# Layer-0 edge aggregation: semaphore hand-off between the vector engine's one-hot/spread tiles and the tensor engine's accumulating matmuls

A Trainium2 kernel in raw Bass, reviewed for correctness before it was run.

## The reference

~~~python
import numpy as np
import jax
import jax.numpy as jnp
def _softmax(x, axis=-1):
    return jax.nn.softmax(x, axis=axis)
def _gelu(x):
    return jax.nn.gelu(x, approximate=True)
def _silu(x):
    return jax.nn.silu(x)
def _sigmoid(x):
    return jax.nn.sigmoid(x)
def _layernorm(x, axis=-1, eps=1e-05):
    m = jnp.mean(x, axis=axis, keepdims=True)
    v = jnp.var(x, axis=axis, keepdims=True)
    return (x - m) / jnp.sqrt(v + eps)
def _scatter_add(tgt, idx, src, axis=0):
    return tgt.at[idx].add(src)
def _segment_sum(src, seg, n):
    return jax.ops.segment_sum(src, seg, n)
kernel_name = 'mk_gnn_preln_d4_gnn_r8_92187a'
def setup_inputs(seed: int=0):
    np.random.seed(seed)
    _w = jnp.asarray
    def _rec_inputs():
        import jax
        import jax.numpy as jnp
        _gk = jax.random.key(seed)
        x = -0.000202 + 1 * jax.random.normal(jax.random.fold_in(_gk, 1), (6250, 64), jnp.float32)
        _s = jax.random.randint(jax.random.fold_in(_gk, 2), (100000,), 0, 6250, jnp.int32)
        _d = jax.random.randint(jax.random.fold_in(_gk, 3), (100000,), 0, 6250, jnp.int32)
        _loop = jnp.arange(6250, dtype=jnp.int32)
        src = jnp.concatenate([_s, _d, _loop])
        dst = jnp.concatenate([_d, _s, _loop])
        _o = jnp.argsort(dst, stable=True)
        src = src[_o]
        dst = dst[_o]
        edge_attr_48 = 5.93493e-05 + 1.00006 * jax.random.normal(jax.random.fold_in(_gk, 12), (206250, 48), jnp.float32)
        edge_type_3 = jax.random.randint(jax.random.fold_in(_gk, 14), (206250,), 0, 3, jnp.int32)
        return (x, src, dst, edge_attr_48, edge_type_3)
    x, src, dst, edge_attr_48, edge_type_3 = _rec_inputs()
    def _L0_gnn_setup():
        import jax, jax.numpy as jnp
        import numpy as np
        N_NODES = 12500
        N_EDGES = 200000
        NODE_IN = 64
        EDGE_OUT = 48
        HIDDEN = 256
        NODE_OUT = 64
        def scatter_mean(src, index, dim_size):
            s = jax.ops.segment_sum(src, index, num_segments=dim_size)
            cnt = jax.ops.segment_sum(jnp.ones((src.shape[0],), src.dtype), index, num_segments=dim_size)
            return s / jnp.maximum(cnt, 1.0)[:, None]
        key = jax.random.key(seed)
        ks = jax.random.split(key, 8)
        x = jax.random.normal(ks[0], (N_NODES, NODE_IN), dtype=jnp.float32)
        edge_index = jax.random.randint(ks[1], (2, N_EDGES), 0, N_NODES, dtype=jnp.int64)
        edge_attr = jax.random.normal(ks[2], (N_EDGES, EDGE_OUT), dtype=jnp.float32)
        u = jax.random.normal(ks[3], (1, 16), dtype=jnp.float32)
        batch = jnp.zeros((N_NODES,), dtype=jnp.int64)
        fan1 = NODE_IN + EDGE_OUT
        W1 = jax.random.uniform(ks[4], (fan1, HIDDEN), minval=-1.0, maxval=1.0) / np.sqrt(fan1)
        b1 = jax.random.uniform(ks[5], (HIDDEN,), minval=-1.0, maxval=1.0) / np.sqrt(fan1)
        W2 = jax.random.uniform(ks[6], (HIDDEN, NODE_OUT), minval=-1.0, maxval=1.0) / np.sqrt(HIDDEN)
        b2 = jax.random.uniform(ks[7], (NODE_OUT,), minval=-1.0, maxval=1.0) / np.sqrt(HIDDEN)
        return {'x': x, 'edge_index': edge_index, 'edge_attr': edge_attr, 'u': u, 'batch': batch, 'W1': W1, 'b1': b1, 'W2': W2, 'b2': b2}
    _L0_gnn_all = _L0_gnn_setup()
    _L0_gnn_in = {k: v for k, v in _L0_gnn_all.items() if k in ('u', 'W1', 'b1', 'W2', 'b2')}
    del _L0_gnn_all
    def _L1_gnn_setup():
        import jax, jax.numpy as jnp
        import numpy as np
        N_NODES = 12500
        key = jax.random.key(seed)
        k1, k2, k3 = jax.random.split(key, 3)
        x = jax.random.normal(k1, (N_NODES, 64), dtype=jnp.float32)
        edge_index = jax.random.randint(k2, (2, 156250), 0, N_NODES, dtype=jnp.int64)
        W = jax.random.normal(k3, (128, 64), dtype=jnp.float32) * (1.0 / np.sqrt(128.0))
        b = jnp.zeros((64,), dtype=jnp.float32)
        return {'x': x, 'edge_index': edge_index, 'W': W, 'b': b}
    _L1_gnn_all = _L1_gnn_setup()
    _L1_gnn_in = {k: v for k, v in _L1_gnn_all.items() if k in ('W', 'b')}
    del _L1_gnn_all
    def _L2_gnn_setup():
        import jax, jax.numpy as jnp
        import numpy as np
        N, E, D, H = (6250, 62500, 64, 8)
        LN_EPS = 1e-05
        SM_EPS = 1e-16
        SLOPE = 0.2
        def layer_norm(x, g, b):
            mu = jnp.mean(x, axis=-1, keepdims=True)
            var = jnp.mean((x - mu) ** 2, axis=-1, keepdims=True)
            return (x - mu) * jax.lax.rsqrt(var + LN_EPS) * g + b
        key = jax.random.key(seed)
        ks = jax.random.split(key, 12)
        glorot = lambda k, shape: jax.random.normal(k, shape, jnp.float32) * np.sqrt(2.0 / (shape[0] + shape[-1]))
        return {'x': jax.random.normal(ks[0], (N, D), jnp.float32), 'edge_index': jax.random.randint(ks[1], (2, E), 0, N, jnp.int64), 'W_att': glorot(ks[2], (D, H * D)), 'att_src': glorot(ks[3], (H, D)), 'att_dst': glorot(ks[4], (H, D)), 'bias_att': jnp.zeros((D,), jnp.float32), 'W1': glorot(ks[5], (D, 2 * D)), 'b1': jnp.zeros((2 * D,), jnp.float32), 'W2': glorot(ks[6], (2 * D, D)), 'b2': jnp.zeros((D,), jnp.float32), 'ln1_g': jnp.ones((D,), jnp.float32), 'ln1_b': jnp.zeros((D,), jnp.float32), 'ln2_g': jnp.ones((D,), jnp.float32), 'ln2_b': jnp.zeros((D,), jnp.float32)}
    _L2_gnn_all = _L2_gnn_setup()
    _L2_gnn_in = {k: v for k, v in _L2_gnn_all.items() if k in ('W_att', 'att_src', 'att_dst', 'bias_att', 'W1', 'b1', 'W2', 'b2', 'ln1_g', 'ln1_b', 'ln2_g', 'ln2_b')}
    del _L2_gnn_all
    def _L3_gnn_setup():
        import jax, jax.numpy as jnp
        import numpy as np
        N_NODES = 12500
        N_EDGES = 125000
        IN_DIM = 64
        OUT_DIM = 64
        NUM_REL = 3
        key = jax.random.key(seed)
        ks = jax.random.split(key, 6)
        x = jax.random.normal(ks[0], (N_NODES, IN_DIM), dtype=jnp.float32)
        edge_index = jax.random.randint(ks[1], (2, N_EDGES), 0, N_NODES, dtype=jnp.int64)
        edge_type = jax.random.randint(ks[2], (N_EDGES,), 0, NUM_REL, dtype=jnp.int64)
        scale = 1.0 / np.sqrt(IN_DIM)
        W_rel = jax.random.uniform(ks[3], (NUM_REL, OUT_DIM, IN_DIM), dtype=jnp.float32, minval=-scale, maxval=scale)
        W_self = jax.random.uniform(ks[4], (OUT_DIM, IN_DIM), dtype=jnp.float32, minval=-scale, maxval=scale)
        b_self = jax.random.uniform(ks[5], (OUT_DIM,), dtype=jnp.float32, minval=-scale, maxval=scale)
        return {'x': x, 'edge_index': edge_index, 'edge_type': edge_type, 'W_rel': W_rel, 'W_self': W_self, 'b_self': b_self}
    _L3_gnn_all = _L3_gnn_setup()
    _L3_gnn_in = {k: v for k, v in _L3_gnn_all.items() if k in ('W_rel', 'W_self', 'b_self')}
    del _L3_gnn_all
    return {'x': x, 'src': src, 'dst': dst, 'edge_attr_48': edge_attr_48, 'edge_type_3': edge_type_3, 'L0_gnn_u': _L0_gnn_in['u'], 'L0_gnn_W1': _L0_gnn_in['W1'], 'L0_gnn_b1': _L0_gnn_in['b1'], 'L0_gnn_W2': _L0_gnn_in['W2'], 'L0_gnn_b2': _L0_gnn_in['b2'], 'L1_gnn_W': _L1_gnn_in['W'], 'L1_gnn_b': _L1_gnn_in['b'], 'L2_gnn_W_att': _L2_gnn_in['W_att'], 'L2_gnn_att_src': _L2_gnn_in['att_src'], 'L2_gnn_att_dst': _L2_gnn_in['att_dst'], 'L2_gnn_bias_att': _L2_gnn_in['bias_att'], 'L2_gnn_W1': _L2_gnn_in['W1'], 'L2_gnn_b1': _L2_gnn_in['b1'], 'L2_gnn_W2': _L2_gnn_in['W2'], 'L2_gnn_b2': _L2_gnn_in['b2'], 'L2_gnn_ln1_g': _L2_gnn_in['ln1_g'], 'L2_gnn_ln1_b': _L2_gnn_in['ln1_b'], 'L2_gnn_ln2_g': _L2_gnn_in['ln2_g'], 'L2_gnn_ln2_b': _L2_gnn_in['ln2_b'], 'L3_gnn_W_rel': _L3_gnn_in['W_rel'], 'L3_gnn_W_self': _L3_gnn_in['W_self'], 'L3_gnn_b_self': _L3_gnn_in['b_self']}
def reference(x, src, dst, edge_attr_48, edge_type_3, L0_gnn_u, L0_gnn_W1, L0_gnn_b1, L0_gnn_W2, L0_gnn_b2, L1_gnn_W, L1_gnn_b, L2_gnn_W_att, L2_gnn_att_src, L2_gnn_att_dst, L2_gnn_bias_att, L2_gnn_W1, L2_gnn_b1, L2_gnn_W2, L2_gnn_b2, L2_gnn_ln1_g, L2_gnn_ln1_b, L2_gnn_ln2_g, L2_gnn_ln2_b, L3_gnn_W_rel, L3_gnn_W_self, L3_gnn_b_self):
    import jax
    import jax.numpy as jnp
    def _L0_gnn_ref(x, edge_index, edge_attr, u, batch, W1, b1, W2, b2):
        import jax, jax.numpy as jnp
        import numpy as np
        N_NODES = 12500
        N_EDGES = 200000
        NODE_IN = 64
        EDGE_OUT = 48
        HIDDEN = 256
        NODE_OUT = 64
        def scatter_mean(src, index, dim_size):
            s = jax.ops.segment_sum(src, index, num_segments=dim_size)
            cnt = jax.ops.segment_sum(jnp.ones((src.shape[0],), src.dtype), index, num_segments=dim_size)
            return s / jnp.maximum(cnt, 1.0)[:, None]
        edge_attr_agg = scatter_mean(edge_attr, edge_index[0], x.shape[0])
        combined = jnp.concatenate([x, edge_attr_agg], axis=1)
        h = jax.nn.relu(combined @ W1 + b1)
        return h @ W2 + b2
    def _L1_gnn_ref(x, edge_index, W, b):
        import jax, jax.numpy as jnp
        import numpy as np
        N_NODES = 12500
        n = x.shape[0]
        row, col = (edge_index[0], edge_index[1])
        neigh = jax.ops.segment_sum(x[row], col, num_segments=n)
        count = jax.ops.segment_sum(jnp.ones_like(col, dtype=x.dtype), col, num_segments=n)
        count = jnp.where(count == 0, jnp.asarray(1.0, x.dtype), count)
        neigh = neigh / count[:, None]
        x_aggr = jnp.concatenate([x, neigh], axis=-1)
        out = x_aggr @ W + b
        return jax.nn.relu(out)
    def _L2_gnn_ref(x, edge_index, W_att, att_src, att_dst, bias_att, W1, b1, W2, b2, ln1_g, ln1_b, ln2_g, ln2_b):
        import jax, jax.numpy as jnp
        import numpy as np
        N, E, D, H = (6250, 62500, 64, 8)
        LN_EPS = 1e-05
        SM_EPS = 1e-16
        SLOPE = 0.2
        def layer_norm(x, g, b):
            mu = jnp.mean(x, axis=-1, keepdims=True)
            var = jnp.mean((x - mu) ** 2, axis=-1, keepdims=True)
            return (x - mu) * jax.lax.rsqrt(var + LN_EPS) * g + b
        n = x.shape[0]
        h = (x @ W_att).reshape(n, H, D)
        a_src = jnp.einsum('nhc,hc->nh', h, att_src)
        a_dst = jnp.einsum('nhc,hc->nh', h, att_dst)
        loops = jnp.arange(n, dtype=edge_index.dtype)
        src = jnp.concatenate([edge_index[0], loops])
        dst = jnp.concatenate([edge_index[1], loops])
        e = a_src[src] + a_dst[dst]
        e = jnp.where(e > 0, e, SLOPE * e)
        m = jax.ops.segment_max(e, dst, num_segments=n)
        e = jnp.exp(e - m[dst])
        s = jax.ops.segment_sum(e, dst, num_segments=n)
        alpha = e / (s[dst] + SM_EPS)
        msg = alpha[:, :, None] * h[src]
        out = jax.ops.segment_sum(msg, dst, num_segments=n)
        att_out = out.mean(axis=1) + bias_att
        x1 = layer_norm(att_out + x, ln1_g, ln1_b)
        ff = jax.nn.relu(x1 @ W1 + b1) @ W2 + b2
        return layer_norm(ff + x1, ln2_g, ln2_b)
    def _L3_gnn_ref(x, edge_index, edge_type, W_rel, W_self, b_self):
        import jax, jax.numpy as jnp
        import numpy as np
        N_NODES = 12500
        N_EDGES = 125000
        IN_DIM = 64
        OUT_DIM = 64
        NUM_REL = 3
        out = x @ W_self.T + b_self
        src = x[edge_index[0]]
        msg = jnp.zeros((src.shape[0], W_rel.shape[1]), dtype=x.dtype)
        for r in range(W_rel.shape[0]):
            msg = msg + jnp.where((edge_type == r)[:, None], src @ W_rel[r].T, 0.0)
        out = out.at[edge_index[1]].add(msg)
        return jax.nn.relu(out)
    edge_index = jnp.stack([src, dst])
    batch0 = jnp.zeros((6250,), jnp.int32)
    h = jnp.maximum(_layernorm(x, axis=-1), 0.0)
    x = x + _L0_gnn_ref(h, edge_index, edge_attr_48, L0_gnn_u, batch0, L0_gnn_W1, L0_gnn_b1, L0_gnn_W2, L0_gnn_b2)
    h = jnp.maximum(_layernorm(x, axis=-1), 0.0)
    x = x + _L1_gnn_ref(h, edge_index, L1_gnn_W, L1_gnn_b)
    h = jnp.maximum(_layernorm(x, axis=-1), 0.0)
    x = x + _L2_gnn_ref(h, edge_index, L2_gnn_W_att, L2_gnn_att_src, L2_gnn_att_dst, L2_gnn_bias_att, L2_gnn_W1, L2_gnn_b1, L2_gnn_W2, L2_gnn_b2, L2_gnn_ln1_g, L2_gnn_ln1_b, L2_gnn_ln2_g, L2_gnn_ln2_b)
    h = jnp.maximum(_layernorm(x, axis=-1), 0.0)
    x = x + _L3_gnn_ref(h, edge_index, edge_type_3, L3_gnn_W_rel, L3_gnn_W_self, L3_gnn_b_self)
    return x
_drawn_inputs = setup_inputs
def setup_inputs(seed=0):
    import zlib
    import numpy as np
    out = dict(_drawn_inputs(seed))
    spreads = {'L1_gnn_b': (0.0, 0.1),
     'L2_gnn_bias_att': (0.0, 0.1),
     'L2_gnn_b1': (0.0, 0.331),
     'L2_gnn_b2': (0.0, 0.1),
     'L2_gnn_ln1_g': (1.0, 0.2),
     'L2_gnn_ln1_b': (0.0, 0.1),
     'L2_gnn_ln2_g': (1.0, 0.2),
     'L2_gnn_ln2_b': (0.0, 0.1)}
    factors = {'edge_attr_48': 3.158,
     'L2_gnn_att_src': 8.0,
     'L2_gnn_att_dst': 8.0,
     'L3_gnn_b_self': 3.989}
    for name, (base, spread) in spreads.items():
        noise = np.random.default_rng([zlib.crc32(name.encode()), seed]).standard_normal(out[name].shape)
        drawn = base * np.exp(spread * noise) if base else spread * noise
        out[name] = jnp.asarray(drawn.astype(out[name].dtype))
    for name, factor in factors.items():
        out[name] = (out[name] * factor).astype(out[name].dtype)
    return out
~~~

## The kernel before

This version failed with a data race:

~~~text
RaceCondition: Single-core race (core 0)
WRITE(part) without proper synchronization with prior op READ(part) which is PE instruction #74, but this WRITE is only synchronized with PE instructions through #37.
Prior Instruction I-336 :  PE Matmult out=[dt.float32@banks_set:[[4096, 128], [1, 490]]] in=[dt.bfloat16@part_set+980:[[6272, 128], [1, 490]], dt.bfloat16@part_set+2940:[[6272, 128], [1, 128]]] start_tensor_calc=False stop_tensor_calc=False tile_size=(128, 128) tile_position=(0, 0) 
Current Instruction I-914 : DVE TensorTensor wait:S[l0_z_added]>=R[DVE_tmp_911] out=[dt.bfloat16@part_set+2940:[[6272, 128], [1, 640]]] in=[dt.float32@banks_set+3584:[[4096, 128], [0, 5], [1, 128]], dt.float32@src_digits0_set:[[36, 128], [1, 5], [0, 128]]] op=AluOpType.is_equal 
~~~

Parts that the change does not touch are left out, as marked.

~~~python
import concourse.bass as bass
from concourse import mybir
from contextlib import ExitStack
f32, i32, bf16 = mybir.dt.float32, mybir.dt.int32, mybir.dt.bfloat16
ALU = mybir.AluOpType
ACT = mybir.ActivationFunctionType
X = mybir.AxisListType.X
P = 128
D = 64
FE = 48
HEADS = 8
HD = HEADS * D
HALF = 26
NACC = 4
JB = 7
BD = 16
GROUP = 4
QUAD = 8
RING = 6
SPLITS = 3
WORDS = SPLITS * HEADS // 2
ROW = D + 1 + WORDS
KEPT = D + 2
BIG = 1e30
BN = 4
HOTS = 4
HS = 20
NZ = HALF - HS
ZB = 10
LN_EPS = 1e-5
# ... lines 31 to 33 left out
class Chain:
    KINDS = ("c", "hw", "sw") + tuple(f"side{n}{t}" for n in range(4) for t in ("", "hw"))
    UNIT = {k: 1 if k == "c" or k[-1].isdigit() else 16 for k in KINDS}
# ... lines 37 to 39 left out
    def prepare(self):
        used = {s[2] for s in self.steps} | ({"c", "pace"} if self.loops else set())
        self.sem = {k: self.ctx.enter_context(self.nc.semaphore(f"{self.name}_{k}")) for k in sorted(used)}
# ... lines 43 to 102 left out
def build(nc, x, src, dst, edge_attr, edge_type, w0a, b0a, w0b, b0b, w1, b1, watt, att_s, att_d, batt, wf1, bf1, wf2,
          bf2, g1, be1, g2, be2, w3, b3, out):
    N, E = x.shape[0], src.shape[0]
    T = -(-E // (P * 2 * HALF)) * 2 * HALF
    EP = P * T
    J = -(-(N + 1) // (P * JB)) * JB
    NP = P * J
    HI = NP // P
    TF = E // P
    REST = E - TF * P
    DUMP = NP
    TAILE = E - (P - 1) * T
    PN, TAILN = N // J, N - N // J * J
    NB = NP // BD
    NQ = -(-(EP // P + NB) // (QUAD * RING)) * RING
    KP = NQ * QUAD
    KW = -(-KP // P)
    BP = NB // 4
    NH = BD * HEADS
    KW4 = -(-(EP // P + NP // BN) // P)
    KP4 = KW4 * P
    HB = HI * BN
    HP = P // 2
    assert TF == T - 1 and 0 < REST < P and 0 < TAILE <= T and HI <= P and PN == P - 1 and 0 < TAILN < J
    def dram(name, shape, dt=f32):
        return nc.dram_tensor(name, shape, dt).ap()
# ... lines 129 to 149 left out
    with top:
        def sb(name, shape, dt=f32, ctx=top):
            return ctx.enter_context(nc.sbuf_tensor(name, shape, dt))
        def sem(name, into=None):
            if into is None:
                return top.enter_context(nc.semaphore(name))
            into.append(nc.alloc_semaphore(name))
# ... lines 157 to 160 left out
        banks = top.enter_context(nc.psum_tensor("banks", [P, 8, 512], f32))
# ... lines 162 to 182 left out
        def normalise(ch, dst_t, src_t, tmp, relu=True, gain=None, shift=None):
            full = [P, J, D]
            s3, q3 = st[:, :].unsqueeze(2), st2[:, :].unsqueeze(2)
            V = "vector"
# ... lines 187 to 316 left out
        V = "vector"
# ... lines 318 to 335 left out
        GROUPS = [(r, min(r + 4, HS)) for r in range(0, HS, 4)]
        NG = len(GROUPS)
        assert NG % 2 and 2 * HS % NACC == 0 and NZ % 2 == 0
        W0 = FE + 1
        ZA = -(-J // ZB)
        ZW = [min(ZB, J - a * ZB) * W0 for a in range(ZA)]
        HAT = ps[ZA - 1][:, 448:448 + HI]
# ... lines 343 to 394 left out
                                        e.dma_start(cnt_d.rearrange("(a b) -> a b", b=P), hist[0:HI, :])], "hw", 2)
        tail0.add("sync", lambda e, i: [e.dma_start(endf[:, :], end_d.rearrange("(p j) -> p j", j=J)),
                                        e.dma_start(degf[:, :], cnt_d.rearrange("(p j) -> p j", j=J))], "hw", 2)
        def ends(e, i):
            e.tensor_scalar(last_i[:, :], endf[:, :], -1.0, 0.0, ALU.add, ALU.max)
            e.tensor_scalar(rdeg[:, :], degf[:, :], 1.0, None, ALU.max)
            e.tensor_scalar(nonempty[:, :], degf[:, :], 0.0, None, ALU.is_gt)
            e.memset(one8[:, :], 1.0)
            e.memset(ones4[:, :], 1.0)
            e.tensor_reduce(cnt4[0:HI, :], hist[0:HI, :].rearrange("p (b d) -> p b d", d=BN), X, ALU.add)
            return e.tensor_reduce(cnt8[0:HI, :], hist[0:HI, :].rearrange("p (b d) -> p b d", d=BD), X, ALU.add)
        tail0.add(V, ends)
        def over_128(e, i):
            e.tensor_scalar(num4_i[0:HI, :], cnt4[0:HI, :], float(P - 1), None, ALU.add)
            return e.tensor_scalar(num8_i[0:HI, :], cnt8[0:HI, :], float(P - 1), None, ALU.add)
        tail0.add(V, over_128)
        def by_128(e, i):
            e.tensor_scalar(num4_i[0:HI, :], num4_i[0:HI, :], 7, None, ALU.logical_shift_right)
            return e.tensor_scalar(num8_i[0:HI, :], num8_i[0:HI, :], 7, None, ALU.logical_shift_right)
        tail0.add(V, by_128)
        def as_floats(e, i):
            e.tensor_copy(num4[0:HI, :], num4_i[0:HI, :])
            return e.tensor_copy(num8[0:HI, :], num8_i[0:HI, :])
        tail0.add(V, as_floats)
        def at_least_one(e, i):
            e.tensor_scalar(num4[0:HI, :], num4[0:HI, :], 1.0, None, ALU.max)
            return e.tensor_scalar(num8[0:HI, :], num8[0:HI, :], 1.0, None, ALU.max)
        tail0.add(V, at_least_one)
        def padding(e, i):
            e.scalar_tensor_tensor(pad4[0:HI, :], num4[0:HI, :], float(P), cnt4[0:HI, :], ALU.mult, ALU.subtract)
            e.tensor_tensor_scan(thru4[0:HI, :], ones4[0:HI, 0:NC4], num4[0:HI, :], 0.0, ALU.mult, ALU.add)
            e.scalar_tensor_tensor(padf[0:HI, :], num8[0:HI, :], float(P), cnt8[0:HI, :], ALU.mult, ALU.subtract)
            return e.tensor_tensor_scan(pieces[0:HI, :], one8[0:HI, :], num8[0:HI, :], 0.0, ALU.mult, ALU.add)
        tail0.add(V, padding)
        def rows_before(e, i):
            e.matmul(ps[5][0:HI, 0:1], upper[0:HI, 0:HI], pieces[0:HI, HEADS - 1:HEADS], start=True, stop=True)
            return e.matmul(ps[5][0:HI, 1:2], upper[0:HI, 0:HI], thru4[0:HI, NC4 - 1:NC4], start=True, stop=True)
        tail0.add("tensor", rows_before)
        tail0.add(V, lambda e, i: e.tensor_copy(base42[0:HI, :], ps[5][0:HI, 0:2]))
        def add_before(e, i):
            e.tensor_scalar(thru4[0:HI, :], thru4[0:HI, :], base42[0:HI, 1:2], None, ALU.add)
            return e.tensor_scalar(pieces[0:HI, :], pieces[0:HI, :], base42[0:HI, 0:1], None, ALU.add)
        tail0.add(V, add_before)
        def quad_rows(e, i):
            e.reciprocal(rdeg[:, :], rdeg[:, :])
            e.scalar_tensor_tensor(node4[0:HI, :].rearrange("p (b d) -> p b d", d=BN),
                                   bc(thru4[0:HI, :].unsqueeze(2), [HI, NC4, BN]), float(BN),
                                   bc(iota[0:HI, 0:BN].unsqueeze(1), [HI, NC4, BN]), ALU.mult, ALU.add)
            return e.tensor_copy(thru4_i[0:HI, 0, :], thru4[0:HI, :])
        tail0.add(V, quad_rows)
        def quad_digits(e, i):
            e.tensor_scalar(thru4_i[0:HI, 1, :], thru4_i[0:HI, 0, :], 7, None, ALU.logical_shift_right)
            return e.tensor_scalar(thru4_i[0:HI, 2, :], thru4_i[0:HI, 0, :], P - 1, None, ALU.bitwise_and)
        tail0.add(V, quad_digits)
        tail0.add(V, lambda e, i: e.tensor_copy(thru4_f[0:HI, :, :], thru4_i[0:HI, 1:3, :]))
        def quad_hots(e, i):
            e.tensor_tensor(hot_hi[0:HI, 0, :, :], bc(ps[7][0:HI, 0:KW4].unsqueeze(1), [HI, NC4, KW4]),
                            bc(thru4_f[0:HI, 0, :].unsqueeze(2), [HI, NC4, KW4]), ALU.is_equal)
            return e.tensor_tensor(hot_lo[0:HI, :, :], bc(ps[7][0:HI, 0:P].unsqueeze(1), [HI, NC4, P]),
                                   bc(thru4_f[0:HI, 1, :].unsqueeze(2), [HI, NC4, P]), ALU.is_equal)
        tail0.add(V, quad_hots)
        tail0.add(V, lambda e, i: e.tensor_tensor(hot_hi[0:HI, 1, :, :], hot_hi[0:HI, 0, :, :],
                                                  bc(pad4[0:HI, :].unsqueeze(2), [HI, NC4, KW4]), ALU.mult))
        def quad_hist(e, i):
            for n in range(2):
                for c in range(NC4):
                    last = e.matmul(ps[5 + n][0:KW4, 0:P], hot_hi[0:HI, n, c, :], hot_lo[0:HI, c, :],
                                    start=(c == 0), stop=(c == NC4 - 1))
            return last
        tail0.add("tensor", quad_hist)
        def quad_sums(e, i):
            e.tensor_scalar(keep4[0:KW4, :], ps[5][0:KW4, 0:P], -1.0, 1.0, ALU.mult, ALU.add)
            for n in range(2):
                last = e.tensor_tensor_scan(cum4[0:KW4, n, :], ones4[0:KW4, :], ps[5 + n][0:KW4, 0:P], 0.0,
                                            ALU.mult, ALU.add)
            return last
        tail0.add(V, quad_sums)
        tail0.add("tensor", lambda e, i: e.matmul(ps[4][0:KW4, 0:2], upper[0:KW4, 0:KW4], cum4[0:KW4, :, P - 1],
                                                  start=True, stop=True))
        tail0.add(V, lambda e, i: e.tensor_copy(base42[0:KW4, :], ps[4][0:KW4, 0:2]))
        def quad_totals(e, i):
            for n in range(2):
                last = e.tensor_scalar(cum4[0:KW4, n, :], cum4[0:KW4, n, :], base42[0:KW4, n:n + 1], None, ALU.add)
            return last
        tail0.add(V, quad_totals)
        def quad_turn(e, i):
            for n in range(2):
                last = e.transpose(ps[5][:, n * KW4:(n + 1) * KW4], cum4[0:KW4, n, :], ident[0:KW4, 0:KW4])
            return last
        tail0.add("tensor", quad_turn)
        def quad_first(e, i):
            e.tensor_scalar(base4[:, :], ps[5][:, 0:KW4], float(BN), None, ALU.mult)
            e.tensor_scalar(k4[:, :], iota[:, 0:KW4], float(P), part_no[:, 0:1], ALU.mult, ALU.add)
            return e.tensor_copy(skip4[:, :], ps[5][:, KW4:2 * KW4])
        tail0.add(V, quad_first)
        tail0.add(V, lambda e, i: e.scalar_tensor_tensor(skip4[:, :], k4[:, :], float(P), skip4[:, :], ALU.mult,
                                                         ALU.subtract))
        tail0.add(V, lambda e, i: e.tensor_scalar(first4_i[:, :], skip4[:, :], float(EP), None, ALU.min))
        tail0.add("sync", lambda e, i: [e.dma_start(row_d.rearrange("(a b) -> a b", b=P), node4[0:HI, :]),
                                        e.dma_start(keep_d.rearrange("(a b) -> a b", b=P), keep4[0:KW4, :])], "hw", 2)
        tail0.add("sync", lambda e, i: e.dma_start(row4_f[:, :], row_d.rearrange("(p j) -> p j", j=J)), "hw")
        tail0.add(V, lambda e, i: e.tensor_scalar(row4_i[:, :], row4_f[:, :], -float(BN), None, ALU.add))
        normalise(tail0, hs, xs, part)
        tail0.add(V, lambda e, i: e.tensor_copy(both[:, :, 0:D], hs[:, :, :]))
        tail0.prepare()
        with ExitStack() as ctx:
            attr = [sb(f"attr{h}", [P, HALF, FE], f32, ctx) for h in range(2)]
            pack = [sb(f"attr_and_one{h}", [P, HALF, FE + 1], f32, ctx) for h in range(2)]
            val = [sb(f"val{h}", [P, HS, D], f32, ctx) for h in range(2)]
            eq = [sb(f"eq{k}", [P, 4, P], f32, ctx) for k in range(2)]
            sfs = [sb(f"src_tile{h}", [P, HS], f32, ctx) for h in range(2)]
            dups = [sb(f"dups{h}", [P, HS], f32, ctx) for h in range(2)]
            scr = [sb(f"scratch{k}", [P, P], f32, ctx) for k in range(8)]
            tgt = sb("target_f", [P, HS], f32, ctx)
            ohlo = [sb(f"onehot_lo{h}", [P, HALF, P], bf16, ctx) for h in range(2)]
            ohhi = [sb(f"onehot_hi{h}", [P, HALF, HI], bf16, ctx) for h in range(2)]
            dig = [sb(f"src_digits{h}", [P, NZ, ZA + 1], f32, ctx) for h in range(2)]
            LOOPS = T // (2 * HALF)
            room = [part[:, :, :].rearrange("p j f -> p (j f)"), both[:, :, :].rearrange("p j f -> p (j f)")]
            taken = [0, 0]
            def borrow(k, n, dt=f32):
                w = n if dt == f32 or dt == i32 else n // 2
                taken[k] += w
                v = room[k][:, taken[k] - w:taken[k]]
                return v if dt == f32 else v.bitcast(dt)
            spread0 = [[borrow(0, ZB * W0, bf16).rearrange("p (b f) -> p b f", f=W0) for n in range(SPLITS)] for k in range(2)]
            place0 = [borrow(0, ZA * P, bf16).rearrange("p (a c) -> p a c", c=P) for k in range(2)]
            left0 = [borrow(0, NZ * W0).rearrange("p (r f) -> p r f", f=W0) for n in range(2)]
            high0 = [borrow(0, NZ * W0, bf16).rearrange("p (r f) -> p r f", f=W0) for n in range(2)]
            HH = 2 * LOOPS
            digs = borrow(1, (HH + 1) * NZ * (ZA + 1))
            dig_v = digs[:, 0:HH * NZ * (ZA + 1)].rearrange("p (h r c) -> p h r c", r=NZ, c=ZA + 1)
            dig_i = borrow(1, HH * NZ, i32).rearrange("p (h r) -> p h r", r=NZ)
            dig_p, dig_j, dig_a = (borrow(1, HH * NZ).rearrange("p (h r) -> p h r", r=NZ) for n in range(3))
            src_z = src0f[:, 0:T].rearrange("p (h r) -> p h r", r=HALF)[:, :, HS:HALF]
            s_attr = [sem(f"l0_attr{h}") for h in range(2)]
            s_stage, s_psrc, s_eq, s_sum, s_val, s_hot, s_hist, s_dup, s_tgt, s_vfree, s_acc = (
                sem(f"l0_{n}") for n in ("staged", "src_rows", "equal", "summed", "values", "onehots", "hist",
                                         "dup", "targets", "val_free", "pace"))
            s_high, s_left, s_spread, s_z, s_dig, s_digits = (
                sem(f"l0_{n}") for n in ("high_parts", "rests", "spread", "z_added", "digits_staged", "digits"))
            s_add = [sem(f"l0_acc{k}") for k in range(NACC)]
            s_init, s_tail, s_pack = sem("l0_init"), sem("l0_tail"), sem("l0_packed")
            attr_v = edge_attr[0:P * TF, :].rearrange("(p t) f -> p t f", t=TF)
            with nc.Block() as block:
                @block.sync
                def _(e):
                    def load(i, h, last=False):
                        e.wait_ge(s_pack, i * 2 + h + 1)
                        t0 = (i * 2 + h) * HALF
                        if last:
                            e.dma_start(attr[h][:, HALF - 1, :], zero[:, 0:FE]).then_inc(s_tail, 16)
                            e.wait_ge(s_tail, 16)
                            e.dma_start(attr[h][0:REST, HALF - 1, :], edge_attr[P * TF:E, :]).then_inc(s_tail, 16)
                            e.wait_ge(s_tail, 32)
                            e.dma_start(attr[h][:, 0:HALF - 1, :], attr_v[:, t0:TF, :]).then_inc(s_attr[h], 16)
                        else:
                            e.dma_start(attr[h][:, :, :], attr_v[:, bass.ds(t0, HALF), :]).then_inc(s_attr[h], 16)
                    if LOOPS > 1:
                        with e.Fori(0, LOOPS - 1) as i:
                            load(i, 0)
                            load(i, 1)
                    load(LOOPS - 1, 0)
                    load(LOOPS - 1, 1, last=True)
                    tail0.run("sync", e)
                @block.tensor
                def _(e):
                    e.sem_inc(s_sum, 2 * NG + 1)
                    e.sem_inc(s_z, 2)
                    e.sem_inc(s_hist, 1)
                    e.wait_ge(s_init, 1)
                    for a in range(ZA):
                        e.matmul(ps[a][:, :], ident[:, :], zero[:, 0:512], start=True, stop=False)
                    def counts(h):
                        for r in range(HALF):
                            last = e.matmul(HAT, ohlo[h][:, r, :], ohhi[h][:, r, :], start=False, stop=False)
                        last.then_inc(s_hist, 1)
                    with e.Fori(0, LOOPS) as i:
                        for h in range(2):
                            hh = i * 2 + h
                            e.wait_ge(s_stage, hh + 1)
                            def rows(k):
                                lo, hi = GROUPS[k]
                                e.wait_ge(s_eq, hh * NG + k + 2)
                                for r in range(lo, hi):
                                    last = e.transpose(ps[5][:, (r - lo) * P:(r - lo + 1) * P],
                                                       bc(sfs[h][:, r:r + 1], [P, P]), ident[:, :])
                                last.then_inc(s_psrc, 1)
                            def sums(k):
                                lo, hi = GROUPS[k]
                                e.wait_ge(s_eq, hh * NG + k + 3)
                                e.wait_ge(s_val, hh * NG + k + 2)
                                if k == 0:
                                    e.wait_ge(s_pack, hh + 3)
                                for r in range(lo, hi):
                                    o = ps[6][:, (r - lo) * D:(r - lo + 1) * D]
                                    same_src = eq[(h + k) % 2][:, r - lo, :]
                                    last = e.matmul(o[:, 0:FE + 1], same_src, pack[h][:, r, :], start=True, stop=True)
                                last.then_inc(s_sum, 1)
                            def z_add(m):
                                e.wait_ge(s_spread, hh * NZ + m + 1)
                                for a in range(ZA):
                                    for n in range(SPLITS):
                                        last = e.matmul(ps[a][:, 0:ZW[a]], place0[m % 2][:, a, :],
                                                        spread0[m % 2][n].rearrange("p b f -> p (b f)")[:, 0:ZW[a]],
                                                        start=False, stop=False)
                                last.then_inc(s_z, 1)
                            rows(0)
                            for k in range(1, NG):
                                rows(k)
                                sums(k - 1)
                            e.wait_ge(s_hot, hh + 1)
                            counts(1 - h)
                            sums(NG - 1)
                            for m in range(NZ):
                                z_add(m)
                    e.wait_ge(s_hot, HH + 1)
                    counts(1)
                    for a in range(ZA):
                        last = e.matmul(ps[a][:, :], ident[:, :], zero[:, 0:512], start=False, stop=True)
                    last.then_inc(s_hist, 1)
                    tail0.run("tensor", e)
                @block.vector
                def _(e):
                    e.tensor_copy(ps[7][:, 0:P], iota[:, :])
                    e.memset(ohlo[1][:, :, :], 0.0)
                    e.memset(ohhi[1][:, :, :], 0.0)
                    for h in range(2):
                        e.memset(val[h][:, :, FE + 1:D], 0.0)
                        last = e.memset(pack[h][:, :, FE:FE + 1], 1.0)
                    last.then_inc(s_init, 1)
                    e.sem_inc(s_eq, 2)
                    e.sem_inc(s_hot, 1)
                    e.sem_inc(s_left, 2)
                    e.sem_inc(s_spread, 1)
                    e.wait_ge(s_init, 1)
                    e.tensor_scalar(dig_i, src_z, 21400.0, None, ALU.mult).then_inc(s_digits, 1)
                    e.wait_ge(s_digits, 1)
                    e.tensor_scalar(dig_i, dig_i, 20, None, ALU.logical_shift_right).then_inc(s_digits, 1)
                    e.wait_ge(s_digits, 2)
                    e.tensor_copy(dig_p, dig_i).then_inc(s_digits, 1)
                    e.wait_ge(s_digits, 3)
                    e.scalar_tensor_tensor(dig_j, dig_p, -float(J), src_z, ALU.mult, ALU.add).then_inc(s_digits, 1)
                    e.wait_ge(s_digits, 4)
                    e.tensor_scalar(dig_i, dig_j, 6554.0, None, ALU.mult).then_inc(s_digits, 1)
                    e.wait_ge(s_digits, 5)
                    e.tensor_scalar(dig_i, dig_i, 16, None, ALU.logical_shift_right).then_inc(s_digits, 1)
                    e.wait_ge(s_digits, 6)
                    e.tensor_copy(dig_a, dig_i).then_inc(s_digits, 1)
                    e.tensor_scalar(dig_p, dig_p, 1.0, None, ALU.add).then_inc(s_digits, 1)
                    e.wait_ge(s_digits, 8)
                    for a in range(ZA):
                        e.scalar_tensor_tensor(dig_v[:, :, :, a], dig_a, float(a), dig_p, ALU.is_equal, ALU.mult)
                    e.scalar_tensor_tensor(dig_v[:, :, :, ZA], dig_a, -float(ZB), dig_j, ALU.mult, ALU.add)\
                     .then_inc(s_digits, 1)
                    e.wait_ge(s_digits, 9)
                    e.tensor_scalar(dig_v[:, :, :, 0:ZA].rearrange("p h r c -> p (h r) c"),
                                    dig_v[:, :, :, 0:ZA].rearrange("p h r c -> p (h r) c"), -1.0, None, ALU.add)\
                     .then_inc(s_digits, 1)
                    def rest_one(hh, h):
                        e.wait_ge(s_high, 2 * hh + 1)
                        e.tensor_tensor(left0[0], pack[h][:, HS:HALF, :], high0[0], ALU.subtract).then_inc(s_left, 1)
                    def rest_two(hh, h):
                        e.wait_ge(s_high, 2 * hh + 2)
                        e.wait_ge(s_left, 2 * hh + 3)
                        e.tensor_tensor(left0[1], left0[0], high0[1], ALU.subtract).then_inc(s_left, 1)
                    def spread(hh, h, m):
                        if m == 0:
                            e.wait_ge(s_dig, hh + 1)
                            e.wait_ge(s_left, 2 * hh + 4)
                        e.wait_ge(s_z, hh * NZ + m + 1)
                        e.tensor_tensor(place0[m % 2], bc(ps[7][:, 0:P].unsqueeze(1), [P, ZA, P]),
                                        bc(dig[h][:, m, 0:ZA].unsqueeze(2), [P, ZA, P]), ALU.is_equal)
                        for n, t in enumerate((pack[h][:, HS + m, :], left0[0][:, m, :], left0[1][:, m, :])):
                            last = e.scalar_tensor_tensor(spread0[m % 2][n], bc(ps[7][:, 0:ZB].unsqueeze(2), [P, ZB, W0]),
                                                          dig[h][:, m, ZA:ZA + 1], bc(t.unsqueeze(1), [P, ZB, W0]),
                                                          ALU.is_equal, ALU.mult)
                        last.then_inc(s_spread, 1)
                    with e.Fori(0, LOOPS) as i:
                        for h in range(2):
                            hh = i * 2 + h
                            t0 = hh * HALF
                            e.wait_ge(s_stage, hh + 1)
                            for k, (lo, hi) in enumerate(GROUPS):
                                G, n, m = hh * NG + k, hi - lo, (h + k) % 2
                                e.wait_ge(s_psrc, G + 1)
                                e.wait_ge(s_sum, G + 2 * NG)
                                e.wait_ge(s_eq, G + 1)
                                for r in range(lo, hi):
                                    e.scalar_tensor_tensor(scr[4 * m + r - lo][:, :], ps[5][:, (r - lo) * P:(r - lo + 1) * P],
                                                           sfs[h][:, r:r + 1], lower[:, :], ALU.is_equal, ALU.mult,
                                                           accum_out=dups[h][:, r:r + 1])
                                e.tensor_tensor(eq[m][:, 0:n, :], ps[5][:, 0:n * P].rearrange("p (r j) -> p r j", j=P),
                                                bc(sfs[h][:, lo:hi].unsqueeze(2), [P, n, P]), ALU.is_equal)\
                                 .then_inc(s_eq, 1)
                                if k == 1:
                                    rest_one(hh, h)
                                if k == 2:
                                    rest_two(hh, h)
                            e.wait_ge(s_eq, (hh + 1) * NG + 2)
                            e.tensor_scalar(dups[h][:, :], dups[h][:, :], 0.0, None, ALU.is_equal).then_inc(s_dup, 1)
                            e.wait_ge(s_dup, hh * 3 + 1)
                            e.scalar_tensor_tensor(tgt[:, :], sfs[h][:, :], dumprow[:, 0:1], dups[h][:, :],
                                                   ALU.subtract, ALU.mult).then_inc(s_dup, 1)
                            e.wait_ge(s_dup, hh * 3 + 2)
                            e.tensor_scalar(tgt[:, :], tgt[:, :], dumprow[:, 0:1], None, ALU.add).then_inc(s_dup, 1)
                            e.wait_ge(s_dup, hh * 3 + 3)
                            e.wait_ge(s_vfree, hh + 1)
                            e.tensor_copy(idx[h][:, 0:HS], tgt[:, :]).then_inc(s_tgt, 1)
                            for m in range(NZ):
                                spread(hh, h, m)
                            e.wait_ge(s_hist, hh + 1)
                            e.tensor_tensor(ohlo[h][:, :, :], bc(ps[7][:, 0:P].unsqueeze(1), [P, HALF, P]),
                                            bc(dlo[:, bass.ds(t0, HALF)].unsqueeze(2), [P, HALF, P]), ALU.is_equal)
                            e.tensor_tensor(ohhi[h][:, :, :], bc(ps[7][:, 0:HI].unsqueeze(1), [P, HALF, HI]),
                                            bc(dhi[:, bass.ds(t0, HALF)].unsqueeze(2), [P, HALF, HI]),
                                            ALU.is_equal).then_inc(s_hot, 1)
                    e.wait_ge(s_hist, 2 * LOOPS + 3)
                    e.wait_ge(s_z, HH * NZ + 2)
                    e.wait_ge(s_dig, HH + 1)
                    tail0.run("vector", e)
                @block.scalar
                def _(e):
                    e.wait_ge(s_init, 1)
                    e.sem_inc(s_val, 2)
                    e.sem_inc(s_pack, 2)
                    e.copy(sfs[0][:, :], src0f[:, 0:HS]).then_inc(s_stage, 1)
                    def digits_of(hh, h):
                        e.wait_ge(s_spread, hh * NZ + 1)
                        e.copy(dig[1 - h][:, :, :], digs[:, bass.ds((hh + 1) * NZ * (ZA + 1), NZ * (ZA + 1))]
                               .rearrange("p (r c) -> p r c", c=ZA + 1)).then_inc(s_dig, 1)
                    e.wait_ge(s_digits, 10)
                    e.copy(dig[0][:, :, :], digs[:, 0:NZ * (ZA + 1)].rearrange("p (r c) -> p r c", c=ZA + 1)).then_inc(s_dig, 1)
                    with e.Fori(0, LOOPS) as i:
                        for h in range(2):
                            hh = i * 2 + h
                            e.wait_ge(s_tgt, hh + 2)
                            e.copy(sfs[1 - h][:, :], src0f[:, bass.ds((hh + 1) * HALF, HS)]).then_inc(s_stage, 1)
                            e.wait_ge(s_attr[h], (i + 1) * 16)
                            e.copy(pack[h][:, :, 0:FE], attr[h][:, :, :]).then_inc(s_pack, 1)
                            e.wait_ge(s_pack, hh + 3)
                            e.wait_ge(s_left, 2 * hh + 1)
                            e.copy(high0[0], pack[h][:, HS:HALF, :]).then_inc(s_high, 1)
                            e.wait_ge(s_vfree, hh + 1)
                            for k, (lo, hi) in enumerate(GROUPS):
                                n = hi - lo
                                e.wait_ge(s_sum, hh * NG + k + 1 + 2 * NG + 1)
                                e.copy(val[h][:, lo:hi, 0:FE + 1],
                                       ps[6][:, 0:n * D].rearrange("p (u f) -> p u f", f=D)[:, :, 0:FE + 1])\
                                 .then_inc(s_val, 1)
                                if k == 0:
                                    e.wait_ge(s_left, 2 * hh + 3)
                                    e.copy(high0[1], left0[0]).then_inc(s_high, 1)
                                if k == 1:
                                    digits_of(hh, h)
                    tail0.run("scalar", e)
                @block.gpsimd
                def _(e):
                    e.sem_inc(s_vfree, 1)
                    e.sem_inc(s_tgt, 2)
                    for k in range(NACC):
                        e.dma_start(acc_d[k][0:1, :], zero[0:1, 0:D]).then_inc(s_add[k], 16)
                    with e.Fori(0, LOOPS) as i:
                        for h in range(2):
                            hh = i * 2 + h
                            e.wait_ge(s_tgt, hh + 3)
                            e.wait_ge(s_val, (hh + 1) * NG + 2)
                            for r in range(HS):
                                q, k = divmod(h * HS + r, NACC)
                                e.wait_ge(s_add[k], (i * (2 * HS // NACC) + q) * 16 + 16)
                                e.sem_inc(s_acc, 1)
                                e.indirect_dma_start(acc_d[k], bass.IndirectOffsetOnAxis(ap=idx[h][:, r:r + 1], axis=0),
                                                     val[h][:, r, :], None, compute_op=ALU.add).then_inc(s_add[k], 16)
                                if r == NACC - 1:
                                    e.sem_inc(s_vfree, 1)
                    for k in range(NACC):
                        e.wait_ge(s_add[k], 16 * (LOOPS * (2 * HS // NACC) + 1))
        src_w4, dst_w4 = srcs[:, 0:KP4].bitcast(i32), digits[:, 0:KP4].bitcast(i32)
        retired4 = []
        s_win4 = [sem(f"quad_windows{w}", retired4) for w in range(KW4 // 5)]
        with ExitStack() as ctx:
            agg = sb("agg", [P, J, D], f32, ctx)
            w0a_s = sb("w0a", [D + FE, 256], f32, ctx)
            w0b_s = sb("w0b", [P, 2, D], f32, ctx)
            b0a_s = sb("b0a", [P, 2], f32, ctx)
            b0b_s = sb("b0b", [P, D], f32, ctx)
            V = "vector"
            ch = chain("nodes0")
            more = [part] + [sb(f"accumulator{k}", [P, J, D], f32, ctx) for k in range(2, NACC)]
            ch.add("sync", lambda e, i: [
                e.dma_start(t[:, :, :], per_node(acc_d[k][0:NP, :])) for k, t in enumerate([agg] + more)] + [
                e.dma_start(w0a_s[:, :], w0a),
                e.dma_start(w0b_s[:, :, :], w0b.rearrange("(c p) n -> p c n", p=P)),
                e.dma_start(b0a_s[:, :], b0a), e.dma_start(b0b_s[:, :], b0b.partition_broadcast(P))], "hw", NACC + 4)
            def windows(e, i):
                for w in range(KW4):
                    for t, d in ((src_w4, srcp_d), (dst_w4, dstp_d)):
                        e.indirect_dma_start(t[:, w * P:(w + 1) * P], None, d.rearrange("(a b) -> a b", b=P),
                                             bass.IndirectOffsetOnAxis(ap=first4_i[:, w:w + 1], axis=1))\
                         .then_inc(s_win4[w // 5], 16)
            ch.beside("gpsimd", windows)
# ... lines 796 to 839 left out
        def edge_pass(name, table, index, gbuf):
            LP = T // (2 * HALF)
# ... lines 842 to 918 left out
        with ExitStack() as ctx:
            NT = 2 * KW4
            NQD = HP // 4
            MM = 2 * HI
            CHUNK = [m * MM // (NQD - 1) for m in range(NQD)]
# ... lines 924 to 1223 left out
        with ExitStack() as ctx:
# ... lines 1225 to 1253 left out
            ROWS = [s * HEADS for s in range(SPLITS)] + [SPLITS * HEADS, SPLITS * HEADS + 4]
# ... lines 1255 to 1258 left out
            TG = [(j, min(j + 4, J)) for j in range(0, J, 4)]
            LB = 512 // (2 * HEADS)
# ... lines 1261 to 1480 left out
        ROUNDS = NQ // RING
        HALFQ = QUAD // GROUP
        W1 = D + 1
        with ExitStack() as ctx:
# ... lines 1485 to 1504 left out
            SMALL = 9
# ... lines 1506 to 1760 left out
        with ExitStack() as ctx:
            UD = 4
            UH = UD * HEADS
            UNITS = [(g, q) for g in range(4) for q in range(BD // UD)]
            NU = len(UNITS)
            GR = 4
# ... lines 1767 to 2012 left out
def kernel(**inputs):
# ... lines 2014 to 2031 left out
    for name, a in given.items():
        a = _np.ascontiguousarray(a)
        arrays[f"in_{name}"] = a
        args.append(nc.dram_tensor(f"in_{name}", a.shape, mybir.dt.from_np(a.dtype), kind="ExternalInput").ap())
    args.append(nc.dram_tensor("out", g["x"].shape, f32, kind="ExternalOutput").ap())
# ... lines 2037 to 2040 left out
~~~

## The change

Each half-tile of 26 edge columns is split. Twenty columns are merged and scattered by indirect DMA, and the remaining six are summed into PSUM by matmuls against a one-hot `place0` and a three-way bf16 split in `spread0`. The vector engine builds these operands in two alternating buffer sets and counts them on `s_spread`; the tensor engine consumes them in `z_add` and returns the buffers on `s_z`. The change sets the `s_spread` value that `z_add` waits for, so that the count matches the starting credit of one and each matmul group starts when its own tile is ready.

~~~diff
--- before.py
+++ after.py
@@ -591,9 +591,9 @@
                                     same_src = eq[(h + k) % 2][:, r - lo, :]
                                     last = e.matmul(o[:, 0:FE + 1], same_src, pack[h][:, r, :], start=True, stop=True)
                                 last.then_inc(s_sum, 1)
                             def z_add(m):
-                                e.wait_ge(s_spread, hh * NZ + m + 1)
+                                e.wait_ge(s_spread, hh * NZ + m + 2)
                                 for a in range(ZA):
                                     for n in range(SPLITS):
                                         last = e.matmul(ps[a][:, 0:ZW[a]], place0[m % 2][:, a, :],
                                                         spread0[m % 2][n].rearrange("p b f -> p (b f)")[:, 0:ZW[a]],
~~~

## The check

The check is the build for the chip, then a run in the instruction-level simulator with its race detector on. The run must end, and the outputs must be finite and agree with the reference within bounds. The ways it can end:

A. it passes
B. a data race: two accesses to the same memory (SBUF, PSUM or DRAM) that nothing orders, a PSUM bank conflict among them
C. a semaphore race: a wait that different increments can meet, or an increment or clear that is not ordered with a wait and can change what the wait sees
D. deadlock or hang: instructions wait on each other for ever, whether the build finds the cycle, the simulator stops, or the run times out
E. NaN or inf turns up in an output or on the way
F. wrong values: finite, but they differ from the reference by more than the check allows
G. a read of memory that was never written or still holds another tile's data, or an access out of bounds
H. the build refuses the kernel: no space, an operand or instruction that the hardware rules do not allow, or a check of the builder such as low-precision accumulation
I. the chip stops the program with an error

## The review, before the run

Sizes: J=49, HI=49, T=1612, LOOPS=31, HH=62, NZ=6, ZA=5, NG=5. Let G = hh*NZ + m.

**Changed wait.** The vector engine starts with `e.sem_inc(s_spread, 1)` and adds one per `spread`, so tile G is complete at G+2. The old wait, G+1, was met by the credit alone at G=0.

The race report fits this. Five opening matmuls plus 66 loop instructions put `z_add(0)`, a=0, n=2 at PE #74. The writer's last PE knowledge was `rows(4)`, which ends at #37. The new `hh * NZ + m + 2` orders that read after the write. The increment sits on the last of four in-order vector instructions, so it covers `place0` too.

**Buffer return.** `s_z` starts at 2, and `spread` waits for G+1, which means `z_add(G-2)` is done. NZ is even, so `m % 2` keeps its parity across halves. Safe.

**Other reader of `s_spread`.** `digits_of` waits for `hh * NZ + 1`, which means all spreads of half hh-1 are done. That frees `dig[1-h]`. The change does not affect it.

**Deadlock with the stricter wait.** `spread(hh, 0)` needs three things:
- `s_dig` at hh+1, which the scalar engine supplies in half hh-1;
- `s_left` at 2hh+4, which is 2 plus two per half;
- `z_add(G-2)`.

The vector engine reaches it after all five groups, which need rows and earlier sums. The tensor engine issues those before `z_add`. `s_hot` at hh+1 needs only the previous half's one-hots. `s_vfree` at hh+1 needs only GpSimd's half hh-1. There is no cycle.

**Rest and high parts.** `rest_one` waits for `s_high` 2hh+1 and `rest_two` for 2hh+2 and `s_left` 2hh+3. The scalar engine waits for `s_left` 2hh+1 and 2hh+3 before rewriting `high0[0]` and `high0[1]`. All counts match.

**`pack[h]` reuse.** The scalar engine's `s_tgt` wait at hh+2 covers the tgt copy of half hh-1, which follows the spreads of hh-2 in the vector stream. The sums of hh-2 are covered by its own `s_sum` waits. Safe.

**PSUM.** `z_add` uses at most 490 columns of banks 0-4; in bank 4 it uses 441, and `HAT` starts at 448. Every bank is opened by a `start=True` zero matmul over 512 columns, after which everything accumulates. This agrees with the PSUM page of the Trainium skill: of the matmuls here, only a first one clears the written bits. Bank 5 is guarded by `s_eq`, bank 6 by `s_val`, and bank 7 is only read in the loop.

**End of loop.** The vector engine waits for `s_hist` 65 (1+62+1+1), `s_z` 374 and `s_dig` 63. All are reached exactly, so the tail may overwrite `part` and `both`.

**Semaphore races.** `s_spread`, `s_z`, `s_left`, `s_high` and `s_dig` are each raised by one engine only.

**Space and numerics.** The borrowed part of `part` is 2992 of 3136 words. The three-term bf16 split keeps about fp32 accuracy. The multipliers 21400/2^20 and 6554/2^16 divide correctly for all node numbers and all j below 49.

**Least trusted place.** At hh=61, `digits_of` copies slot 62 of `digs`. The slot is allocated by `(HH + 1) * NZ * (ZA + 1)`, but `dig_v` fills only slots 0-61. No spread uses the copy. If `both` was never written before this block, however, the scalar engine copies NaN, and a check on intermediate values could object. The shown lines do not settle it. `src0f` is over-read in the same way and presumably was handled.

The tail's evacuation of banks 0-4 is also hidden, and it must come before the later matmul into `ps[4][0:KW4, 0:2]`.

The earlier run stopped in the first half, so nothing after it has been exercised with the new path.

Chances: A 0.64, B 0.09, C 0.02, D 0.03, E 0.08, F 0.08, G 0.04, H 0.01, I 0.01.

Forecast: A

## The result

The version read memory that it had not written, or went out of bounds.

~~~text
RuntimeError: Attempt to read data for sbuf tensor both (id: 44) accessed memory that's potentially conflicting with
  - dst_tmp (line 152, 
~~~

## The repair

A later version passed the same check. Against the failing version:

~~~diff
--- before.py
+++ after.py
@@ -452,26 +452,26 @@
                             bc(thru4_f[0:HI, 0, :].unsqueeze(2), [HI, NC4, KW4]), ALU.is_equal)
             return e.tensor_tensor(hot_lo[0:HI, :, :], bc(ps[7][0:HI, 0:P].unsqueeze(1), [HI, NC4, P]),
                                    bc(thru4_f[0:HI, 1, :].unsqueeze(2), [HI, NC4, P]), ALU.is_equal)
         tail0.add(V, quad_hots)
         tail0.add(V, lambda e, i: e.tensor_tensor(hot_hi[0:HI, 1, :, :], hot_hi[0:HI, 0, :, :],
                                                   bc(pad4[0:HI, :].unsqueeze(2), [HI, NC4, KW4]), ALU.mult))
         def quad_hist(e, i):
             for n in range(2):
                 for c in range(NC4):
-                    last = e.matmul(ps[5 + n][0:KW4, 0:P], hot_hi[0:HI, n, c, :], hot_lo[0:HI, c, :],
+                    last = e.matmul(ps[5 - n][0:KW4, 0:P], hot_hi[0:HI, n, c, :], hot_lo[0:HI, c, :],
                                     start=(c == 0), stop=(c == NC4 - 1))
             return last
         tail0.add("tensor", quad_hist)
         def quad_sums(e, i):
             e.tensor_scalar(keep4[0:KW4, :], ps[5][0:KW4, 0:P], -1.0, 1.0, ALU.mult, ALU.add)
             for n in range(2):
-                last = e.tensor_tensor_scan(cum4[0:KW4, n, :], ones4[0:KW4, :], ps[5 + n][0:KW4, 0:P], 0.0,
+                last = e.tensor_tensor_scan(cum4[0:KW4, n, :], ones4[0:KW4, :], ps[5 - n][0:KW4, 0:P], 0.0,
                                             ALU.mult, ALU.add)
             return last
         tail0.add(V, quad_sums)
         tail0.add("tensor", lambda e, i: e.matmul(ps[4][0:KW4, 0:2], upper[0:KW4, 0:KW4], cum4[0:KW4, :, P - 1],
                                                   start=True, stop=True))
         tail0.add(V, lambda e, i: e.tensor_copy(base42[0:KW4, :], ps[4][0:KW4, 0:2]))
         def quad_totals(e, i):
             for n in range(2):
                 last = e.tensor_scalar(cum4[0:KW4, n, :], cum4[0:KW4, n, :], base42[0:KW4, n:n + 1], None, ALU.add)
@@ -611,18 +611,19 @@
                     e.wait_ge(s_hot, HH + 1)
                     counts(1)
                     for a in range(ZA):
                         last = e.matmul(ps[a][:, :], ident[:, :], zero[:, 0:512], start=False, stop=True)
                     last.then_inc(s_hist, 1)
                     tail0.run("tensor", e)
                 @block.vector
                 def _(e):
                     e.tensor_copy(ps[7][:, 0:P], iota[:, :])
+                    e.memset(digs[:, HH * NZ * (ZA + 1):(HH + 1) * NZ * (ZA + 1)], 0.0)
                     e.memset(ohlo[1][:, :, :], 0.0)
                     e.memset(ohhi[1][:, :, :], 0.0)
                     for h in range(2):
                         e.memset(val[h][:, :, FE + 1:D], 0.0)
                         last = e.memset(pack[h][:, :, FE:FE + 1], 1.0)
                     last.then_inc(s_init, 1)
                     e.sem_inc(s_eq, 2)
                     e.sem_inc(s_hot, 1)
                     e.sem_inc(s_left, 2)
~~~

## Which parts matter

Each of these was run through the same check:

- only the part of the repair at lines 461 to 461 (from `last = e.matmul(ps[5 + n][0:KW4, 0:P], hot_hi[0:HI, n, c, :], hot_lo[0`) of the failing version: read memory that it had not written, or went out of bounds, as before
- only the part of the repair at lines 468 to 468 (from `last = e.tensor_tensor_scan(cum4[0:KW4, n, :], ones4[0:KW4, :], ps[5 +`) of the failing version: read memory that it had not written, or went out of bounds, as before
- only the part of the repair at lines 620 to 620 (from `e.memset(ohlo[1][:, :, :], 0.0)`) of the failing version: failed with a data race ("PsumBankConflict: PSUM bank conflict (core 0): PE WRITE(banks) and the earlier Activation READ(banks) both use PSUM bank 6, partitions 0-31, and nothing orders them: the earlier instruction is Activation instruction #638 and engine PE is only synchronized with Activation instructions through #637. Two engines may not access one 2048-byte PSUM bank within the same 32-partition quadrant at the same time, reads included and whether or not their bytes overlap (here partitions 0-127 on Activation and 0-24 on PE): the bank is one single-ported RAM per partitio")
- the repair without its part at lines 461 to 461 (from `last = e.matmul(ps[5 + n][0:KW4, 0:P], hot_hi[0:HI, n, c, :], hot_lo[0`) of the failing version: failed with a data race ("PsumBankConflict: PSUM bank conflict (core 0): PE WRITE(banks) and the earlier Activation READ(banks) both use PSUM bank 6, partitions 0-31, and nothing orders them: the earlier instruction is Activation instruction #638 and engine PE is only synchronized with Activation instructions through #637. Two engines may not access one 2048-byte PSUM bank within the same 32-partition quadrant at the same time, reads included and whether or not their bytes overlap (here partitions 0-127 on Activation and 0-24 on PE): the bank is one single-ported RAM per partitio")
- the repair without its part at lines 468 to 468 (from `last = e.tensor_tensor_scan(cum4[0:KW4, n, :], ones4[0:KW4, :], ps[5 +`) of the failing version: failed with a data race ("PsumBankConflict: PSUM bank conflict (core 0): DVE READ(banks) and the earlier Activation READ(banks) both use PSUM bank 6, partitions 0-31, and nothing orders them: the earlier instruction is Activation instruction #638 and engine DVE is only synchronized with Activation instructions through #637. Two engines may not access one 2048-byte PSUM bank within the same 32-partition quadrant at the same time, reads included and whether or not their bytes overlap (here partitions 0-127 on Activation and 0-24 on DVE): the bank is one single-ported RAM per partit")
- the repair without its part at lines 620 to 620 (from `e.memset(ohlo[1][:, :, :], 0.0)`) of the failing version: read memory that it had not written, or went out of bounds, as before

## Why

The wait that was changed is sound. No run shown with the change reports the `place0` race again. Removing that race let the run go on past its first half-tile to a fault that was already in the code.

**The unwritten slot.** With T = 1612, LOOPS is 31 and HH is 62. NZ is 6 and ZA is 5, so one slot of `digs` is 6 × 6 = 36 words.

- `digs = borrow(1, (HH + 1) * NZ * (ZA + 1))` takes 63 slots from `both`. It is the first borrow from that tensor, so it starts at word 0.
- `dig_v` views only `digs[:, 0:HH * NZ * (ZA + 1)]`, which is slots 0 to 61. The preparation before the loop fills exactly these.
- `digits_of(hh, h)` copies slot hh + 1. The last call, at hh = 61, reads slot 62, words 2232 to 2267 of `both`.

Within the block, nothing shown writes those words before that copy. The shown `tensor_copy(both[:, :, 0:D], ...)` is a `tail0` step, and the scalar engine runs its loop before `tail0`. The simulator still counts the bytes as `dst_tmp`, an earlier tensor. By the numbering of the left-out markers, line 152 is the `return` of the `sb` helper. The simulator therefore refuses the read.

**The line that removes it.** The added `e.memset(digs[:, HH * NZ * (ZA + 1):(HH + 1) * NZ * (ZA + 1)], 0.0)` writes exactly that slot, on the vector engine, ahead of the increment of `s_init`. The runs decide: this line alone moves the failure elsewhere, and the repair without it fails as before.

It makes the read defined but changes no result. The last copy lands in `dig[0]`, and the spreads still to come, those of hh = 61, read `dig[1]`. Skipping the last copy while still raising `s_dig` to 63 should do as well (not run).

**The other two lines cure a second fault.** With the memset alone, the check reports a conflict in PSUM bank 6. `quad_hist` writes `ps[5 + n][0:KW4, 0:P]`, which for n = 1 is bank 6. KW4 is 25, matching "0-24 on PE" in the message.

The scalar engine's `val` copies read bank 6. `s_val` starts at 2 and rises by 310 to 312. The tensor engine's highest wait is in `sums(4)` at hh = 61: 61 × 5 + 4 + 2 = 311. That covers 309 copies, so the last one is unordered. This fits "#638" against "#637", because only a semaphore wait stands between the last two copies in the scalar stream, and the ids in the first race report fit a count that leaves waits out.

None of the vector engine's three closing waits supplies the missing order. Its `s_dig` wait of 63 is met at k = 1, before the last copy.

`ps[5 - n]` uses banks 5 and 4 instead, so these two steps leave bank 6 alone. Both lines are needed. Without the matmul line, the PE write conflicts. Without the scan line, the vector engine still reads bank 6, where the histogram no longer is. In the shown steps, the next write to bank 4 is the later `ps[4][0:KW4, 0:2]` matmul, a chain step after the scan has read it. This cures the conflict by avoiding the bank; no new ordering is added.

Neither bank line has anything to do with the reported read.

**Not settled.** The message is cut off and names no instruction. The earlier use of `dst_tmp` and the allocation of `both` are among the left-out lines.

## On a chip

The unwritten read would most likely do no harm on a chip: by the code, stale words are copied once into `dig[0]` and no later `spread` reads them, so only the checker objects. The masked bank 6 fault is different in kind: the Trainium skill's PSUM page says that two engines on one bank and quadrant at once raise a hardware error and that colliding reads mostly return wrong data, but nothing shown tells whether the two accesses would really overlap in time.

## The review in hindsight

The review named the cause and chose another letter. Its least trusted place was exactly this: "At hh=61, `digits_of` copies slot 62 of `digs`", with `dig_v` filling only slots 0 to 61.

The next statement, "No spread uses the copy.", is true. The weighing went wrong: the review expected the read to yield NaN at worst, stopped at "The shown lines do not settle it.", and gave E 0.08 and G 0.04. The simulator judges the read itself, whether or not its value is used. `both` is storage that was allocated outside the block and borrowed for scratch, and the only write to it shown outside the borrowed views comes in `tail0`, after the loop. That was reason to give G far more than 0.04, although earlier uses of `both` are indeed left out.

A second fault was missed in shown lines. The review wrote "bank 6 by `s_val`" and closed the matter. That holds inside the loop only. `ps[5 + n]` in `quad_hist` reaches bank 6 in the tail, and the review's own style of count, 311 waited for against 312 reached, would have shown the last copy uncovered by the shown waits. "End of loop" checked `part` and `both` but no PSUM bank against the scalar engine.

The account of the changed wait was right: the counting of PE #74 and #37 fits the race report.

## What to carry to other kernels

When a loop prefetches the next slot, evaluate the index on the last trip and find the line that writes that slot; space allocated for it is not a write, and an unused value does not excuse the read. For every PSUM bank that a tail reuses, compare the last wait in the loop with the final semaphore value, since a wait that protects the next trip can leave the last reader uncovered. When a fix removes an early failure, review everything after that point as code that has never run.
